# Ordering of the group-norm variance statistics among the tensor, vector and scalar engines

A Trainium2 kernel in raw Bass, reviewed for correctness before it was run.

## The reference

~~~python
import numpy as np
import jax
import jax.numpy as jnp
def _softmax(x, axis=-1):
    return jax.nn.softmax(x, axis=axis)
def _gelu(x):
    return jax.nn.gelu(x, approximate=True)
def _silu(x):
    return jax.nn.silu(x)
def _sigmoid(x):
    return jax.nn.sigmoid(x)
def _layernorm(x, axis=-1, eps=1e-5):
    m = jnp.mean(x, axis=axis, keepdims=True)
    v = jnp.var(x, axis=axis, keepdims=True)
    return (x - m) / jnp.sqrt(v + eps)
def _scatter_add(tgt, idx, src, axis=0):
    return tgt.at[idx].add(src)
def _segment_sum(src, seg, n):
    return jax.ops.segment_sum(src, seg, n)
kernel_name = 'mk_conv_preact_d1_conv_nchw64_bc1bca'
def setup_inputs(seed: int = 0):
    np.random.seed(seed)
    _w = jnp.asarray
    def _rec_inputs():
        import jax
        import jax.numpy as jnp
        _gk = jax.random.key(seed)
        x = -7.109e-05 + 0.9999 * jax.random.normal(jax.random.fold_in(_gk, 1), (16, 64, 256, 256), jnp.float32)
        return x
    x = _rec_inputs()
    def _L0_conv_setup():
        import jax, jax.numpy as jnp
        import numpy as np
        EPS = 1e-08
        QMAX = 127.0
        def _act_quant(x):
            xc = jnp.clip(x, -8.0, 8.0)
            s = jnp.maximum(jnp.max(jnp.abs(jax.lax.stop_gradient(xc))), EPS) / QMAX
            x_int = jnp.clip(jnp.round(xc / s), -QMAX, QMAX)
            return xc + jax.lax.stop_gradient(x_int * s - xc)
        def _weight_quant(w):
            s = jnp.maximum(jnp.mean(jnp.abs(w), axis=(1, 2, 3), keepdims=True), EPS)
            w_q = jnp.clip(jnp.round(w / s), -1.0, 1.0)
            return w + jax.lax.stop_gradient(w_q * s - w)
        key = jax.random.key(seed)
        k1, k2 = jax.random.split(key)
        x = jax.random.normal(k1, (16, 64, 256, 256), dtype=jnp.float32)
        w = jax.random.normal(k2, (64, 64, 1, 1), dtype=jnp.float32) * np.sqrt(2.0 / 64.0)
        return {'x': x, 'weight': w}
    _L0_conv_all = _L0_conv_setup()
    _L0_conv_in = {k: v for k, v in _L0_conv_all.items() if k in ('weight', )}
    del _L0_conv_all
    return {
        "x": x,
        "L0_conv_weight": _L0_conv_in["weight"],
    }
def reference(x, L0_conv_weight):
    import jax
    import jax.numpy as jnp
    def _L0_conv_ref(x, weight):
        import jax, jax.numpy as jnp
        import numpy as np
        EPS = 1e-08
        QMAX = 127.0
        def _act_quant(x):
            xc = jnp.clip(x, -8.0, 8.0)
            s = jnp.maximum(jnp.max(jnp.abs(jax.lax.stop_gradient(xc))), EPS) / QMAX
            x_int = jnp.clip(jnp.round(xc / s), -QMAX, QMAX)
            return xc + jax.lax.stop_gradient(x_int * s - xc)
        def _weight_quant(w):
            s = jnp.maximum(jnp.mean(jnp.abs(w), axis=(1, 2, 3), keepdims=True), EPS)
            w_q = jnp.clip(jnp.round(w / s), -1.0, 1.0)
            return w + jax.lax.stop_gradient(w_q * s - w)
        xq = _act_quant(x)
        wq = _weight_quant(weight)
        return jax.lax.conv_general_dilated(xq, wq, window_strides=(1, 1), padding=((0, 0), (0, 0)), lhs_dilation=(1, 1), rhs_dilation=(1, 1), dimension_numbers=('NCHW', 'OIHW', 'NCHW'), feature_group_count=1)
    def _gn(v, G=32, eps=1e-5):
        B_, C_, H_, W_ = v.shape
        g = v.reshape(B_, G, C_ // G, H_, W_)
        m = jnp.mean(g, axis=(2, 3, 4), keepdims=True)
        s = jnp.var(g, axis=(2, 3, 4), keepdims=True)
        return ((g - m) / jnp.sqrt(s + eps)).reshape(v.shape)
    def _ln_c(v, eps=1e-6):
        m = jnp.mean(v, axis=1, keepdims=True)
        s = jnp.var(v, axis=1, keepdims=True)
        return (v - m) / jnp.sqrt(s + eps)
    def _ln_t(v, eps=1e-5):
        m = jnp.mean(v, axis=-1, keepdims=True)
        s = jnp.var(v, axis=-1, keepdims=True)
        return (v - m) / jnp.sqrt(s + eps)
    def _to_tokens(v):
        B_, C_, H_, W_ = v.shape
        return v.reshape(B_, C_, H_ * W_).transpose(0, 2, 1)
    def _from_tokens(t, like):
        B_, C_, H_, W_ = like.shape
        return t.transpose(0, 2, 1).reshape(B_, C_, H_, W_)
    x = x + _L0_conv_ref(_gn(x), L0_conv_weight)
    return x
_drawn_inputs = setup_inputs
def setup_inputs(seed=0):
    import zlib
    import numpy as np
    out = dict(_drawn_inputs(seed))
    spreads = {}
    factors = {}
    for name, (base, spread) in spreads.items():
        noise = np.random.default_rng([zlib.crc32(name.encode()), seed]).standard_normal(out[name].shape)
        drawn = base * np.exp(spread * noise) if base else spread * noise
        out[name] = jnp.asarray(drawn.astype(out[name].dtype))
    for name, factor in factors.items():
        out[name] = (out[name] * factor).astype(out[name].dtype)
    return out
~~~

## The kernel before

This version failed with a data race:

~~~text
PsumBankConflict: PSUM bank conflict (core 0): PE WRITE(product) and the earlier DVE READ(product) both use PSUM bank 2, partitions 0-31, and nothing orders them: the earlier instruction is DVE instruction #149 and engine PE is only synchronized with DVE instructions through #148. Two engines may not access one 2048-byte PSUM bank within the same 32-partition quadrant at the same time, reads included and whether or not their bytes overlap (here partitions 0-127 on DVE and 0-127 on PE): the bank is one single-ported RAM per partition and the hardware does not arbitrate. On trn2 the NEFF runs to completion and NRT reports TRAINIUM_NC_ERROR_TYPE_PSUM_COLLISION (NRT_EXEC_COMPLETED_WITH_ERR, code 1004), a colliding read can return corrupted data and a colliding Activation or DVE write is mostly dropped; measured for every pairing of a PE write, an Activation read or write and a DVE read or write in one block, clean across quadrants and across banks. Order the two with a semaphore wait, or put them on different banks. (neuron-cc's scheduler fences such pairs, in a pass concourse does not run; Tile serializes the accesses to each PSUM bank.)
[cut]
~~~

~~~python
from contextlib import ExitStack
import concourse.bass as bass
from concourse import mybir
ALU = mybir.AluOpType
ACT = mybir.ActivationFunctionType
AX_X = mybir.AxisListType.X
F32 = mybir.dt.float32
BF16 = mybir.dt.bfloat16
I16 = mybir.dt.int16
P = 128
COLS = 4096
HALF = COLS // 2
KEPT = 5
RING1 = 7
RING2 = 8
SLOTS = RING1 + KEPT
TURN = 2 * RING1
PRE = 8
BANK = 512
GROUPS_NORM = 32
GN_EPS = 1e-5
QUANT_EPS = 1e-8
QMAX = 127.0
CLIP = 8.0
PIECES = 3
FOLD = PIECES * BANK
PLAIN = COLS - 2 * FOLD
def preact_quant_conv_kernel(nc: bass.Bass, x: bass.AP, weight: bass.AP, out: bass.AP):
    B, C, H, W = x.shape
    PIX = H * W
    CO = weight.shape[0]
    assert CO == C and 2 * C == P
    group_size = C // GROUPS_NORM * PIX
    TILES = B
    TC = C * PIX // (P * COLS)
    CHUNKS = TILES * TC
    N1 = CHUNKS - TC
    REST = TC - KEPT
    USES = REST + N1
    TURNS = (N1 - PRE) // TURN
    SHIFT = (-(USES - RING1)) % RING1
    KEPT_PART = KEPT * COLS // TURNS
    SOON = N1 + 1 - TURN
    EXTRA = 2
    HALVED = 2
    EARLY = min(SLOTS + KEPT, 2 * TC - 1)
    GC = P // (group_size // COLS)
    BLOCK1 = P // GC
    BLOCK2 = BLOCK1 // TC
    OWN = P // TC
    assert GC == 4 and BLOCK1 == 32 and BLOCK2 == 4 and OWN == GC * BLOCK2
    assert PRE + TURNS * TURN == N1 and TURNS * KEPT_PART == KEPT * COLS and KEPT_PART % BANK == 0
    assert TC < EARLY <= 2 * TC and TC == RING2 and REST <= RING1
    flat = x.rearrange("b c h w -> (b c h w)")
    x_chunks = flat.rearrange("(k p f) -> k p f", p=P, f=COLS)
    x_rows = flat.rearrange("(t p c f) -> t c p f", p=P, c=TC, f=COLS)
    out_rows = out.rearrange("b c h w -> (b c h w)").rearrange("(t p c f) -> t c p f", p=P, c=TC, f=COLS)
    w_rows = weight.rearrange("o i a b -> o (i a b)")
    with ExitStack() as ctx:
        def sb(name, shape, dt=F32):
            return ctx.enter_context(nc.sbuf_tensor(name, shape, dt))
        def sem(name):
            return ctx.enter_context(nc.semaphore(name))
        ring = sb("ring", [P, SLOTS, COLS])
        halves = ring[:, :, :].rearrange("p s (h f) -> p (s h) f", h=2)
        kept_parts = ring[:, RING1:SLOTS, :].rearrange("p s f -> p (s f)").rearrange("p (t e) -> p t e", e=KEPT_PART)
        levels = sb("levels", [P, 2, HALF], I16)
        ints = levels[:, :, :].bitcast(BF16)
        shared = levels[:, :, :].rearrange("p h f -> p (h f)").bitcast(F32)
        folded = [shared[:, n * BANK:(n + 1) * BANK] for n in range(PIECES)]
        first_sums = sb("first_sums", [P, TC])
        first_sum = sb("first_sum", [P, 1])
        first_sq_sums = sb("first_sq_sums", [P, REST + TURNS])
        first_sq_maxs = sb("first_sq_maxs", [P, REST + TURNS])
        tail_sum = sb("tail_sum", [P, 1])
        tail_max = sb("tail_max", [P, 1])
        eps = sb("eps", [P, 1])
        group_stats = sb("group_stats", [P, 2, N1 + 1])
        square_sums = sb("square_sums", [P, N1 + 1])
        square_maxs = sb("square_maxs", [P, N1 + 1])
        largest = sb("largest", [P, 1])
        largest_so_far = sb("largest_so_far", [P, 2])
        amax = sb("amax", [P, 8])
        by_row = sb("by_row", [P, 2, TILES - 1, TC])
        row_stats = sb("row_stats", [P, 2, TILES])
        act_affine = sb("act_affine", [P, 2, TILES])
        tile_affine = sb("tile_affine", [P, 2, 2, 1])
        out_scale = sb("out_scale", [P, 1])
        w_small = sb("w_small", [P, 4])
        w_lhsT = sb("w_lhsT", [P, P], BF16)
        ident = sb("ident", [P, P])
        neg_mean1 = sb("neg_mean1", [P, P])
        neg_mean2 = sb("neg_mean2", [P, P])
        pick = sb("pick", [P, P])
        own_chunk = sb("own_chunk", [P, TC])
        taken = [0]
        def small(cols):
            taken[0] += cols
            assert taken[0] <= HALF
            return shared[:, taken[0] - cols:taken[0]]
        w_dup = small(C)
        w_below = small(C)
        w_half = small(C // 2).bitcast(BF16)
        w_tern = small(P // 2).bitcast(BF16)
        ident_bf = small(P // 2).bitcast(BF16)
        in_block1 = small(P // BLOCK1)
        in_block2 = small(P // BLOCK2)
        heads1 = small(P // BLOCK1)
        parity = small(2)
        taken[0] = FOLD
        var_eps = small(N1 + 1)
        std = small(N1 + 1)
        work = small(2 * (N1 + 1)).rearrange("p (s n) -> p s n", s=2)
        product = ctx.enter_context(nc.psum_tensor("product", [P, 2, HALF], F32))
        banks = product[:, :, :].rearrange("p h (b n) -> p (h b) n", n=BANK)
        parts_ps = [banks[:, b, :] for b in range(2)]
        first_mean_ps = banks[:, 2, 0:1]
        w_ps = banks[:, 3, 0:P]
        pair_junk = product[:, 1, :]
        kept_squares = product[:, :, :].rearrange("p h f -> p (h f)")[:, 2 * HALF - KEPT_PART:2 * HALF]
        var_ps = banks[:, 2, 0:N1 + 1]
        picked_ps = banks[:, 3, 0:2 * (N1 + 1)]
        row_ps = banks[:, 0, 0:P]
        w_loaded = sem("w_loaded")
        filled = sem("filled")
        masked = sem("masked")
        masks_ready = sem("masks_ready")
        ident_ready = sem("ident_ready")
        matrices_ready = sem("matrices_ready")
        w_tern_ready = sem("w_tern_ready")
        w_transposed = sem("w_transposed")
        w_lhsT_ready = sem("w_lhsT_ready")
        kept_loaded = [sem(f"kept_loaded{c}") for c in range(KEPT)]
        first_summed = sem("first_summed")
        first_mean_made = sem("first_mean_made")
        first_mean_kept = sem("first_mean_kept")
        kept_squared = sem("kept_squared")
        first_merged = sem("first_merged")
        grouped = [sem(f"grouped{s}") for s in range(RING1)]
        x_folded = sem("x_folded")
        piece_summed = sem("piece_summed")
        part_made = sem("part_made")
        mean_kept = sem("mean_kept")
        squared = sem("squared")
        maxed = sem("maxed")
        var_made = sem("var_made")
        std_guess = sem("std_guess")
        rows_maxed = sem("rows_maxed")
        row_turned = sem("row_turned")
        picked = sem("picked")
        peak_kept = sem("peak_kept")
        amax_guess = sem("amax_guess")
        stats_ready = sem("stats_ready")
        quant_ready = sem("quant_ready")
        affine_ready = sem("affine_ready")
        vec_step = sem("vec_step")
        loaded = [sem(f"loaded{s}") for s in range(SLOTS)]
        tile_affine_set = sem("tile_affine_set")
        scaled = sem("scaled")
        clip_done = sem("clip_done")
        multiplied = sem("multiplied")
        combined = sem("combined")
        kept_stored = [sem(f"kept_stored{c}") for c in range(KEPT)]
        stored = [sem(f"stored{s}") for s in range(SLOTS)]
        def slot1(i):
            return (i + SHIFT) % RING1
        def loads1(i, t):
            first = [k for k in range(RING1) if slot1(k) == slot1(i)][0]
            return t * (16 * TURN // RING1) + 16 * ((i - first) // RING1 + 1)
        def slot2(t, c):
            if isinstance(t, int) and t * TC + c < EARLY:
                m = t * TC + c
                return RING1 + m if m < KEPT else m - KEPT
            return (c - EARLY + 2 * TC) % RING2
        def at_quarter(q):
            return slice(q % 2 * (HALF // 2), (q % 2 + 1) * (HALF // 2))
        def uses2(t, c):
            if isinstance(t, int) and t * TC + c < EARLY:
                return 1
            return t + ((c - EARLY) // RING2 + 2)
        block = ctx.enter_context(nc.Block())
        @block.sync
        def _(sp):
            for c in range(KEPT):
                sp.dma_start(ring[:, RING1 + c, :], x_rows[0, c]).then_inc(kept_loaded[c], 16)
            for i in range(REST):
                sp.dma_start(ring[:, slot1(i), :], x_rows[0, KEPT + i]).then_inc(grouped[slot1(i)], 16)
            def load1(g, t):
                i = REST + g
                if i >= RING1:
                    sp.wait_ge(maxed, t * TURN + (i - RING1 + 1))
                sp.dma_start(ring[:, slot1(i), :], x_chunks[t * TURN + (TC + g)]).then_inc(grouped[slot1(i)], 16)
            for g in range(PRE):
                load1(g, 0)
            with sp.Fori(0, TURNS) as t:
                for g in range(PRE, PRE + TURN):
                    load1(g, t)
            def load2(t, c):
                s = slot2(t, c)
                m = t * TC + c
                if isinstance(t, int) and m < SLOTS:
                    sp.wait_ge(maxed, USES - SLOTS + m + 1)
                elif isinstance(t, int) and m < EARLY:
                    sp.wait_ge(kept_stored[m - SLOTS], 32 if m - SLOTS < HALVED else 16)
                else:
                    sp.wait_ge(stored[s], 16 * (uses2(t, c) - 1))
                sp.dma_start(ring[:, s, :], x_rows[t, c]).then_inc(loaded[s], 16)
            for c in range(KEPT, TC):
                load2(0, c)
            for c in range(TC):
                load2(1, c)
            with sp.Fori(2, TILES) as t:
                for c in range(TC):
                    load2(t, c)
            for c in range(KEPT):
                sp.wait_ge(kept_stored[c], 32 if c < HALVED else 16)
            for s in range(RING1 + EARLY - SLOTS):
                last = max(m for m in range(KEPT, CHUNKS) if slot2(m // TC, m % TC) == s)
                sp.wait_ge(stored[s], 16 * uses2(last // TC, last % TC))
        @block.gpsimd
        def _(pool):
            pool.memset(own_chunk[:, :], 1.0).then_inc(filled, 1)
            pool.memset(in_block1, 1.0).then_inc(filled, 1)
            pool.memset(in_block2, 1.0).then_inc(filled, 1)
            pool.memset(heads1, 0.0).then_inc(filled, 1)
            pool.memset(ident[:, :], 0.0).then_inc(filled, 1)
            pool.memset(ident_bf, 0.0).then_inc(filled, 1)
            pool.memset(eps[:, :], GN_EPS).then_inc(filled, 1)
            pool.wait_ge(filled, 7)
            for m, width, n in ((ident[:, :], 1, P), (ident_bf, 1, P), (heads1, BLOCK1, P // BLOCK1)):
                pool.affine_select(out=m, in_=m, compare_op=ALU.not_equal, fill=1.0, base=0,
                                   pattern=[[-width, n]], channel_multiplier=1).then_inc(ident_ready, 1)
            tables = [(own_chunk[:, :], OWN), (in_block1, BLOCK1), (in_block2, BLOCK2)]
            for table, width in tables:
                pool.affine_select(out=table, in_=table, compare_op=ALU.is_ge, fill=0.0, base=0,
                                   pattern=[[-width, P // width]], channel_multiplier=1).then_inc(masked, 1)
            pool.wait_ge(masked, 3)
            for table, width in tables:
                pool.affine_select(out=table, in_=table, compare_op=ALU.is_ge, fill=0.0, base=width - 1,
                                   pattern=[[width, P // width]], channel_multiplier=-1).then_inc(masks_ready, 1)
            def fold(g, t):
                i = REST + g
                chunk = ring[:, slot1(i), :]
                pool.wait_ge(grouped[slot1(i)], loads1(i, t))
                for n in range(PIECES):
                    if isinstance(t, int) and t == 0 and g == 0:
                        pool.wait_ge(first_summed, 1)
                    elif n + 1 < PIECES:
                        pool.wait_ge(piece_summed, t * (TURN * (PIECES - 1)) + ((g - 1) * (PIECES - 1) + n + 1))
                    else:
                        pool.wait_ge(part_made, t * TURN + g)
                    a = PLAIN + n * BANK
                    pool.tensor_tensor(folded[n], chunk[:, a:a + BANK], chunk[:, a + FOLD:a + FOLD + BANK],
                                       ALU.add).then_inc(x_folded, 1)
            for g in range(PRE):
                fold(g, 0)
            with pool.Fori(0, TURNS) as t:
                for g in range(PRE, PRE + TURN):
                    fold(g, t)
        @block.scalar
        def _(act):
            for h in range(2):
                act.dma_start(w_dup[h:P:2, :], w_rows).then_inc(w_loaded, 16)
            def close(g, t):
                k = t * TURN + g
                act.wait_ge(part_made, k + 1)
                nc.scalar.activation(parts_ps[g % 2], parts_ps[g % 2], ACT.Copy,
                                     accum_out=group_stats[:, 0, bass.ds(k + 1, 1)]).then_inc(mean_kept, 1)
            def squares(g, t):
                k = t * TURN + g
                chunk = ring[:, slot1(REST + g), :]
                act.wait_ge(mean_kept, k + 1)
                nc.scalar.activation(chunk, chunk, ACT.Square, bias=group_stats[:, 0, bass.ds(k + 1, 1)],
                                     accum_out=square_sums[:, bass.ds(k + 1, 1)]).then_inc(squared, 1)
            def squares_of_last():
                act.wait_ge(mean_kept, N1)
                for h, total in ((0, square_sums[:, N1:N1 + 1]), (1, tail_sum[:, :])):
                    part = halves[:, 2 * slot1(USES - 1) + h, :]
                    nc.scalar.activation(part, part, ACT.Square, bias=group_stats[:, 0, N1:N1 + 1],
                                         accum_out=total).then_inc(squared, 1)
            def squares_of_rest(i):
                chunk = ring[:, slot1(i), :]
                act.wait_ge(first_mean_kept, 1)
                nc.scalar.activation(chunk, chunk, ACT.Square, bias=group_stats[:, 0, 0:1],
                                     accum_out=first_sq_sums[:, i:i + 1]).then_inc(squared, 1)
            def squares_of_kept(j):
                nc.scalar.activation(kept_squares, kept_parts[:, bass.ds(j, 1), :], ACT.Square,
                                     bias=group_stats[:, 0, 0:1],
                                     accum_out=first_sq_sums[:, bass.ds(j + REST, 1)]).then_inc(kept_squared, 1)
            def roots(n, first, cols):
                act.wait_ge(var_made, n)
                nc.scalar.activation(std[:, first:first + cols], var_ps[:, first:first + cols], ACT.Sqrt,
                                     scale=-1.0, bias=eps[:, :]).then_inc(std_guess, 1)
            act.wait_ge(filled, 7)
            nc.scalar.activation(amax[:, 7:8], eps[:, :], ACT.Sqrt)
            for i in range(REST):
                squares_of_rest(i)
            close(0, 0)
            for g in range(PRE):
                close(g + 1, 0)
                squares(g, 0)
                if g == 1:
                    squares_of_kept(0)
            with act.Fori(0, TURNS - 1) as t:
                for g in range(PRE, PRE + TURN):
                    close(g + 1, t)
                    squares(g, t)
                    if g == PRE + 1:
                        squares_of_kept(t + 1)
            for g in range(PRE, PRE + TURN - 2):
                close(g + 1, TURNS - 1)
                squares(g, TURNS - 1)
                if g == PRE + 4:
                    roots(1, 0, SOON)
            squares(PRE + TURN - 2, TURNS - 1)
            close(PRE + TURN - 1, TURNS - 1)
            squares_of_last()
            roots(2, SOON, TURN)
            act.wait_ge(peak_kept, 1)
            nc.scalar.activation(amax[:, 1:2], amax[:, 0:1], ACT.Sqrt).then_inc(amax_guess, 1)
            act.wait_ge(quant_ready, 1)
            def store(t, c):
                s = slot2(t, c)
                done = kept_stored[c] if isinstance(t, int) and t == 0 and c < KEPT else stored[s]
                act.wait_ge(combined, EXTRA + t * (2 * TC) + 2 * (c + 1))
                act.dma_start(out_rows[t, c], ring[:, s, :]).then_inc(done, 16)
            def store_half(c, h):
                act.wait_ge(combined, 2 * (h + 1) if c == 0 else EXTRA + 2 * c + (h + 1))
                act.dma_start(out_rows[0, c][:, h * HALF:(h + 1) * HALF],
                              halves[:, 2 * slot2(0, c) + h, :]).then_inc(kept_stored[c], 16)
            act.wait_ge(kept_loaded[0], 16)
            for q in range(4):
                nc.scalar.activation(levels[:, q // 2, at_quarter(q)], halves[:, 2 * slot2(0, 0) + q // 2, at_quarter(q)],
                                     ACT.Identity, bias=act_affine[:, 1, 0:1],
                                     scale=act_affine[:, 0, 0:1]).then_inc(scaled, 1)
            store_half(0, 0)
            for c in range(1, TC):
                s = slot2(0, c)
                if c < KEPT:
                    act.wait_ge(kept_loaded[c], 16)
                else:
                    act.wait_ge(loaded[s], 16)
                for h in range(2):
                    act.wait_ge(multiplied, EXTRA + (2 * c + h - 1))
                    nc.scalar.activation(levels[:, h, :], halves[:, 2 * s + h, :], ACT.Identity,
                                         bias=act_affine[:, 1, 0:1], scale=act_affine[:, 0, 0:1]).then_inc(scaled, 1)
                    if c == 1:
                        store_half(h, 1 - h)
                    elif c == 2 and h == 0:
                        store_half(1, 1)
                if c > 2:
                    store(0, c - 1)
            act.wait_ge(affine_ready, 1)
            def row_tile(t):
                for c in range(TC):
                    a = c // (TC // 2)
                    if c % (TC // 2) == 0:
                        nc.scalar.activation(tile_affine[:, a, :, :], act_affine[:, :, bass.ds(t, 1)],
                                             ACT.Copy).then_inc(tile_affine_set, 1)
                        act.wait_ge(tile_affine_set, t * 2 + (a - 1))
                    s = slot2(t, c)
                    act.wait_ge(loaded[s], 16 * uses2(t, c))
                    for h in range(2):
                        act.wait_ge(multiplied, t * (2 * TC) + (EXTRA + 2 * c + h - 1))
                        nc.scalar.activation(levels[:, h, :], halves[:, 2 * s + h, :], ACT.Identity,
                                             bias=tile_affine[:, a, 1, :],
                                             scale=tile_affine[:, a, 0, :]).then_inc(scaled, 1)
                    if c > 0:
                        store(t, c - 1)
                    else:
                        store(t - 1, TC - 1)
            row_tile(1)
            with act.Fori(2, TILES) as t:
                row_tile(t)
            store(TILES - 1, TC - 1)
        @block.vector
        def _(dve):
            steps = [0]
            def then(instruction):
                steps[0] += 1
                instruction.then_inc(vec_step, 1)
                dve.wait_ge(vec_step, steps[0])
            dve.wait_ge(ident_ready, 3)
            nc.vector.tensor_scalar(pick[:, :].rearrange("p (k j e) -> p k j e", k=TC, j=GC),
                                    heads1.rearrange("p (k j e) -> p k j e", k=1, e=1)
                                    .broadcast_to([P, TC, GC, BLOCK2]),
                                    1.0, None, ALU.mult).then_inc(matrices_ready, 1)
            then(nc.vector.tensor_reduce(parity, ident[:, :].rearrange("p (i h) -> p h i", h=2), AX_X, ALU.add))
            dve.wait_ge(masks_ready, 3)
            for m, table, width in ((neg_mean1, in_block1, BLOCK1), (neg_mean2, in_block2, BLOCK2)):
                nc.vector.tensor_scalar(m[:, :].rearrange("p (q e) -> p q e", e=width),
                                        table.rearrange("p (q e) -> p q e", e=1).broadcast_to([P, P // width, width]),
                                        -1.0 / group_size, None, ALU.mult).then_inc(matrices_ready, 1)
            dve.wait_ge(w_loaded, 32)
            then(nc.vector.tensor_reduce(w_small[:, 0:1], w_dup, AX_X, ALU.add, apply_absolute_value=True))
            then(nc.vector.tensor_scalar(w_small[:, 1:2], w_small[:, 0:1], 1.0 / C, QUANT_EPS, ALU.mult, ALU.max))
            then(nc.vector.tensor_scalar(w_small[:, 2:3], w_small[:, 1:2], 0.5, None, ALU.mult))
            then(nc.vector.tensor_scalar(w_small[:, 3:4], w_small[:, 1:2], -0.5, None, ALU.mult))
            then(nc.vector.tensor_scalar(w_below, w_dup, w_small[:, 3:4], None, ALU.is_lt))
            then(nc.vector.scalar_tensor_tensor(w_half, w_dup, w_small[:, 2:3], w_below, ALU.is_gt, ALU.subtract))
            nc.vector.tensor_tensor(w_tern.rearrange("p (i h) -> p i h", h=2),
                                    w_half.rearrange("p (i h) -> p i h", h=1).broadcast_to([P, C, 2]),
                                    parity.rearrange("p (i h) -> p i h", i=1).broadcast_to([P, C, 2]),
                                    ALU.mult).then_inc(w_tern_ready, 1)
            dve.wait_ge(w_transposed, 1)
            nc.vector.tensor_copy(w_lhsT[:, :], w_ps).then_inc(w_lhsT_ready, 1)
            for c in range(TC):
                if c < KEPT:
                    s = RING1 + c
                    dve.wait_ge(kept_loaded[c], 16)
                else:
                    s = slot1(c - KEPT)
                    dve.wait_ge(grouped[s], loads1(c - KEPT, 0))
                then(nc.vector.scalar_tensor_tensor(pair_junk, halves[:, 2 * s, :], 0.0, halves[:, 2 * s + 1, :],
                                                    ALU.add, ALU.add, accum_out=first_sums[:, c:c + 1]))
            nc.vector.tensor_reduce(first_sum[:, :], first_sums[:, :], AX_X, ALU.add).then_inc(first_summed, 1)
            dve.wait_ge(first_mean_made, 1)
            nc.vector.tensor_copy(group_stats[:, 0, 0:1], first_mean_ps).then_inc(first_mean_kept, 1)
            def maxima(g, t):
                k = t * TURN + g
                dve.wait_ge(squared, k + (REST + 1))
                nc.vector.tensor_reduce(square_maxs[:, bass.ds(k + 1, 1)], ring[:, slot1(REST + g), :], AX_X,
                                        ALU.max).then_inc(maxed, 1)
            def maxima_of_rest(i):
                dve.wait_ge(squared, i + 1)
                nc.vector.tensor_reduce(first_sq_maxs[:, i:i + 1], ring[:, slot1(i), :], AX_X,
                                        ALU.max).then_inc(maxed, 1)
            def maxima_of_kept(j):
                dve.wait_ge(kept_squared, j + 1)
                return nc.vector.tensor_reduce(first_sq_maxs[:, bass.ds(j + REST, 1)], kept_squares, AX_X, ALU.max)
            half_rstd = group_stats[:, 1, :]
            rstd_square = work[:, 1, :]
            def statistics(n, first, cols):
                at = slice(first, first + cols)
                dve.wait_ge(var_made, n)
                nc.vector.tensor_scalar(var_eps[:, at], var_ps[:, at], -1.0, GN_EPS, ALU.mult, ALU.add)
                dve.wait_ge(std_guess, n)
                then(nc.vector.reciprocal(work[:, 0, at], std[:, at]))
                then(nc.vector.tensor_tensor(work[:, 1, at], work[:, 0, at], var_eps[:, at], ALU.mult))
                then(nc.vector.tensor_tensor(work[:, 0, at], work[:, 1, at], std[:, at], ALU.add))
                then(nc.vector.reciprocal(half_rstd[:, at], work[:, 0, at]))
                nc.vector.tensor_tensor(rstd_square[:, at], half_rstd[:, at], half_rstd[:, at],
                                        ALU.mult).then_inc(stats_ready, 1)
                dve.wait_ge(stats_ready, n)
            def largest_of(n, first, cols):
                at = slice(first, first + cols)
                then(nc.vector.tensor_tensor(work[:, 0, at], square_maxs[:, at], rstd_square[:, at], ALU.mult))
                then(nc.vector.tensor_reduce(largest_so_far[:, n:n + 1], work[:, 0, at], AX_X, ALU.max))
            for i in range(REST):
                maxima_of_rest(i)
            for g in range(PRE):
                maxima(g, 0)
                if g == 1:
                    maxima_of_kept(0)
            with dve.Fori(0, TURNS - 1) as t:
                for g in range(PRE, PRE + TURN):
                    maxima(g, t)
                    if g == PRE + 1:
                        maxima_of_kept(t + 1)
            for g in range(PRE, PRE + TURN - 1):
                maxima(g, TURNS - 1)
                if g == PRE:
                    nc.vector.tensor_reduce(square_sums[:, 0:1], first_sq_sums[:, :], AX_X,
                                            ALU.add).then_inc(first_merged, 1)
                    then(nc.vector.tensor_reduce(square_maxs[:, 0:1], first_sq_maxs[:, :], AX_X, ALU.max))
                elif g == PRE + 6:
                    statistics(1, 0, SOON)
                    largest_of(0, 0, SOON)
            last_slot = slot1(USES - 1)
            dve.wait_ge(squared, USES)
            then(nc.vector.tensor_reduce(square_maxs[:, N1:N1 + 1], halves[:, 2 * last_slot, :], AX_X, ALU.max))
            dve.wait_ge(squared, USES + 1)
            statistics(2, SOON, TURN)
            largest_of(1, SOON, TURN)
            then(nc.vector.tensor_reduce(largest_so_far[:, 0:1], largest_so_far[:, :], AX_X, ALU.max))
            nc.vector.tensor_reduce(tail_max[:, :], halves[:, 2 * last_slot + 1, :], AX_X, ALU.max).then_inc(maxed, 1)
            dve.wait_ge(maxed, USES)
            nc.vector.scalar_tensor_tensor(largest[:, :], tail_max[:, :], rstd_square[:, N1:N1 + 1],
                                           largest_so_far[:, 0:1], ALU.mult, ALU.max).then_inc(rows_maxed, 1)
            own = own_chunk[:, :].rearrange("p (t k) -> p t k", t=1).broadcast_to([P, TILES - 1, TC])
            dve.wait_ge(picked, 1)
            def own_rows(i):
                at = picked_ps[:, i * (N1 + 1) + 1:(i + 1) * (N1 + 1)].rearrange("p (t k) -> p t k", k=TC)
                return nc.vector.tensor_tensor(by_row[:, i, :, :], at, own, ALU.mult)
            own_rows(0)
            dve.wait_ge(row_turned, 1)
            then(nc.vector.tensor_reduce(amax[:, 2:3], row_ps, AX_X, ALU.max))
            nc.vector.tensor_scalar(amax[:, 0:1], amax[:, 2:3], 0.25 * CLIP * CLIP, 0.25 * QUANT_EPS * QUANT_EPS,
                                    ALU.min, ALU.max).then_inc(peak_kept, 1)
            then(own_rows(1))
            dve.wait_ge(peak_kept, 1)
            dve.wait_ge(amax_guess, 1)
            then(nc.vector.reciprocal(amax[:, 3:4], amax[:, 1:2]))
            then(nc.vector.scalar_tensor_tensor(amax[:, 4:5], amax[:, 3:4], amax[:, 0:1], amax[:, 1:2],
                                                ALU.mult, ALU.add))
            then(nc.vector.reciprocal(amax[:, 5:6], amax[:, 4:5]))
            then(nc.vector.tensor_scalar(act_affine[:, 0, 0:1], half_rstd[:, 0:1], amax[:, 5:6], 2.0 * QMAX,
                                         ALU.mult, ALU.mult))
            nc.vector.tensor_tensor(act_affine[:, 1, 0:1], act_affine[:, 0, 0:1], group_stats[:, 0, 0:1],
                                    ALU.mult).then_inc(quant_ready, 1)
            then(nc.vector.tensor_scalar(out_scale[:, :], amax[:, 4:5], 1.0 / QMAX, w_small[:, 1:2],
                                         ALU.mult, ALU.mult))
            def affine_of_rest():
                then(nc.vector.tensor_reduce(row_stats[:, :, 1:TILES], by_row[:, :, :, :], AX_X, ALU.add))
                then(nc.vector.tensor_scalar(act_affine[:, 0, 1:TILES], row_stats[:, 1, 1:TILES], amax[:, 5:6], 2.0 * QMAX,
                                             ALU.mult, ALU.mult))
                nc.vector.tensor_tensor(act_affine[:, 1, 1:TILES], act_affine[:, 0, 1:TILES], row_stats[:, 0, 1:TILES],
                                        ALU.mult).then_inc(affine_ready, 1)
            def quantise(h, u, at=slice(0, HALF)):
                dve.wait_ge(scaled, u + 1)
                nc.vector.tensor_scalar(ints[:, h, at], levels[:, h, at], QMAX, -QMAX,
                                        ALU.min, ALU.max).then_inc(clip_done, 1)
            def combine(s, h, u, at=slice(0, HALF)):
                dve.wait_ge(multiplied, u + 1)
                part = halves[:, 2 * s + h, at]
                nc.vector.scalar_tensor_tensor(part, product[:, h, at], out_scale[:, :], part,
                                               ALU.mult, ALU.add).then_inc(combined, 1)
            quantise(0, 0, at_quarter(0))
            for q in range(4):
                if q < 3:
                    quantise((q + 1) // 2, q + 1, at_quarter(q + 1))
                else:
                    quantise(0, 4)
                combine(slot2(0, 0), q // 2, q, at_quarter(q))
            def row_tile(t, first=0, last=False):
                for c in range(first, TC):
                    for h in range(2):
                        u = t * (2 * TC) + (EXTRA + 2 * c + h)
                        if not (last and c + 1 == TC and h == 1):
                            quantise(1 - h, u + 1)
                        combine(slot2(t, c), h, u)
                    if isinstance(t, int) and t == 0 and c == 3:
                        affine_of_rest()
            row_tile(0, first=1)
            row_tile(1)
            with dve.Fori(2, TILES - 1) as t:
                row_tile(t)
            row_tile(TILES - 1, last=True)
        @block.tensor
        def _(pe):
            pe.wait_ge(matrices_ready, 3)
            pe.wait_ge(w_tern_ready, 1)
            pe.matmul(w_ps, w_tern, ident_bf, start=True, stop=True).then_inc(w_transposed, 1)
            def part(g, t):
                i = REST + g
                if not (isinstance(t, int) and t == 0 and g < 2):
                    pe.wait_ge(mean_kept, t * TURN + (g - 1))
                pe.wait_ge(grouped[slot1(i)], loads1(i, t))
                for n in range(PLAIN // BANK):
                    pe.matmul(parts_ps[g % 2], neg_mean1[:, :], ring[:, slot1(i), n * BANK:(n + 1) * BANK],
                              start=(n == 0), stop=False)
                for n in range(PIECES):
                    pe.wait_ge(x_folded, t * (TURN * PIECES) + (g * PIECES + n + 1))
                    pe.matmul(parts_ps[g % 2], neg_mean1[:, :], folded[n], start=False,
                              stop=(n + 1 == PIECES)).then_inc(piece_summed if n + 1 < PIECES else part_made, 1)
            pe.wait_ge(first_summed, 1)
            pe.matmul(first_mean_ps, neg_mean2[:, :], first_sum[:, :], start=True, stop=True).then_inc(first_mean_made, 1)
            for g in range(PRE):
                part(g, 0)
            with pe.Fori(0, TURNS - 1) as t:
                for g in range(PRE, PRE + TURN):
                    part(g, t)
            for g in range(PRE, PRE + TURN):
                part(g, TURNS - 1)
                if g == PRE + 3:
                    pe.wait_ge(first_merged, 1)
                    pe.matmul(var_ps[:, 0:1], neg_mean2[:, :], square_sums[:, 0:1], start=True, stop=True)
                    pe.wait_ge(squared, REST + SOON - 1)
                    pe.matmul(var_ps[:, 1:SOON], neg_mean1[:, :], square_sums[:, 1:SOON],
                              start=True, stop=True).then_inc(var_made, 1)
            pe.wait_ge(squared, USES + 1)
            pe.matmul(var_ps[:, SOON:N1 + 1], neg_mean1[:, :], square_sums[:, SOON:N1 + 1], start=True, stop=False)
            pe.matmul(var_ps[:, N1:N1 + 1], neg_mean1[:, :], tail_sum[:, :], start=False, stop=True).then_inc(var_made, 1)
            pe.wait_ge(stats_ready, 2)
            pe.matmul(picked_ps, pick[:, :], group_stats[:, :, :].rearrange("p s n -> p (s n)"),
                      start=True, stop=True).then_inc(picked, 1)
            pe.wait_ge(rows_maxed, 1)
            pe.matmul(row_ps, largest[:, :].broadcast_to([P, P]), ident[:, :], start=True, stop=True).then_inc(row_turned, 1)
            pe.wait_ge(w_lhsT_ready, 1)
            def unit(u, h, first, cols, used):
                pe.wait_ge(clip_done, u + 1)
                if used is not None:
                    pe.wait_ge(combined, used)
                for n in range(first, first + cols):
                    mm = pe.matmul(product[:, h, n * BANK:(n + 1) * BANK], w_lhsT[:, :],
                                   ints[:, h, n * BANK:(n + 1) * BANK], start=True, stop=True)
                mm.then_inc(multiplied, 1)
            for q in range(4):
                unit(q, q // 2, q % 2 * 2, 2, None)
            def row_tile(t, first=0):
                for c in range(first, TC):
                    for h in range(2):
                        u = t * (2 * TC) + (EXTRA + 2 * c + h)
                        unit(u, h, 0, HALF // BANK, u - 1)
            row_tile(0, first=1)
            with pe.Fori(1, TILES) as t:
                row_tile(t)
_INS = ['x', 'L0_conv_weight']
_OUTS = [((16, 64, 256, 256), 'float32')]
def kernel(**inputs):
    import numpy as _np
    import concourse.bacc as _bacc
    from concourse import mybir as _mybir
    from concourse.bass_utils import run_bass_kernel_spmd as _run
    nc = _bacc.Bacc("TRN2", target_bir_lowering=False, num_devices=1)
    arrays, args = {}, []
    for name in _INS:
        a = _np.ascontiguousarray(inputs[name])
        arrays[f"in_{name}_dram"] = a
        args.append(nc.dram_tensor(f"in_{name}_dram", a.shape, _mybir.dt.from_np(a.dtype), kind="ExternalInput").ap())
    for i, (shape, dtype) in enumerate(_OUTS):
        dt = _mybir.dt.from_np(_np.dtype(dtype))
        args.append(nc.dram_tensor(f"out_{i}_dram", shape, dt, kind="ExternalOutput").ap())
    preact_quant_conv_kernel(nc, *args)
    r = _run(nc, [arrays], core_ids=[0])
    return r.results[0]["out_0_dram"]
~~~

## The change

The variance columns in `var_ps` are produced in two batches: the first `SOON` columns while chunks still stream, and the last `TURN` after the final chunk. The change makes the tensor engine wait for the first batch's statistics before it writes the second batch into the same PSUM bank. It also fences the vector engine's copy of the variance out of PSUM.

~~~diff
--- before.py
+++ after.py
@@ -432,9 +432,9 @@
             rstd_square = work[:, 1, :]
             def statistics(n, first, cols):
                 at = slice(first, first + cols)
                 dve.wait_ge(var_made, n)
-                nc.vector.tensor_scalar(var_eps[:, at], var_ps[:, at], -1.0, GN_EPS, ALU.mult, ALU.add)
+                then(nc.vector.tensor_scalar(var_eps[:, at], var_ps[:, at], -1.0, GN_EPS, ALU.mult, ALU.add))
                 dve.wait_ge(std_guess, n)
                 then(nc.vector.reciprocal(work[:, 0, at], std[:, at]))
                 then(nc.vector.tensor_tensor(work[:, 1, at], work[:, 0, at], var_eps[:, at], ALU.mult))
                 then(nc.vector.tensor_tensor(work[:, 0, at], work[:, 1, at], std[:, at], ALU.add))
@@ -567,8 +567,9 @@
                     pe.matmul(var_ps[:, 0:1], neg_mean2[:, :], square_sums[:, 0:1], start=True, stop=True)
                     pe.wait_ge(squared, REST + SOON - 1)
                     pe.matmul(var_ps[:, 1:SOON], neg_mean1[:, :], square_sums[:, 1:SOON],
                               start=True, stop=True).then_inc(var_made, 1)
+            pe.wait_ge(stats_ready, 1)
             pe.wait_ge(squared, USES + 1)
             pe.matmul(var_ps[:, SOON:N1 + 1], neg_mean1[:, :], square_sums[:, SOON:N1 + 1], start=True, stop=False)
             pe.matmul(var_ps[:, N1:N1 + 1], neg_mean1[:, :], tail_sum[:, :], start=False, stop=True).then_inc(var_made, 1)
             pe.wait_ge(stats_ready, 2)
~~~

## The check

The check is the build for the chip, then a run in the instruction-level simulator with its race detector on. The run must end, and the outputs must be finite and agree with the reference within bounds. The ways it can end:

A. it passes
B. a data race: two accesses to the same memory (SBUF, PSUM or DRAM) that nothing orders, a PSUM bank conflict among them
C. a semaphore race: a wait that different increments can meet, or an increment or clear that is not ordered with a wait and can change what the wait sees
D. deadlock or hang: instructions wait on each other for ever, whether the build finds the cycle, the simulator stops, or the run times out
E. NaN or inf turns up in an output or on the way
F. wrong values: finite, but they differ from the reference by more than the check allows
G. a read of memory that was never written or still holds another tile's data, or an access out of bounds
H. the build refuses the kernel: no space, an operand or instruction that the hardware rules do not allow, or a check of the builder such as low-precision accumulation
I. the chip stops the program with an error

## The review, before the run

Sizes: TC = 8, CHUNKS = 128, N1 = 120, REST = 3, USES = 123, TURNS = 8, TURN = 14, SOON = 107. `var_ps` is 121 columns of bank 2, on all four quadrants.

**The reported conflict.** Counting vector instructions through the last turn puts `maxima(14)` at #148. #149 is then the `var_eps` tensor_scalar of `statistics(1, 0, SOON)`. The tensor engine reached #148 only indirectly: the load of g = 21 waits on `maxed`, and that load feeds the last squares. The new `pe.wait_ge(stats_ready, 1)` is met by the final tensor_tensor of `statistics(1)`. The vector engine issues that instruction only after waiting on #149 through `then`. The write of `var_ps[:, SOON:N1 + 1]` is now ordered behind that read.

**Deadlock.** `statistics(1)` needs `var_made` 1, sent after part g = PRE+3, and `std_guess` 1, sent by the scalar engine after `squares(12)`. Neither depends on the new wait, which follows every `part`. The later `pe.wait_ge(stats_ready, 2)` is unaffected. Safe.

**Counts.** `squared` ends at 3 + 119 + 2 = 124 = USES + 1. `stats_ready` ends at 2, from one engine. `then` keeps `vec_step` and `steps[0]` equal, since no call to it lies inside a `Fori`. Safe.

**Scalar and vector reads of bank 2, first batch.** `roots(1, 0, SOON)` follows `squares(12)` on the scalar engine. The vector engine reads only after `maxima(14)`, which waits for `squared` ≥ 112 + 4 = 116. That increment comes from `squares(14)`, later in scalar order than `roots(1)`. The two reads are ordered.

**Scalar and vector reads of bank 2, second batch.** This place deserves the least trust.
- The scalar engine runs `squares_of_last()` and then `roots(2, SOON, TURN)`. That does `act.wait_ge(var_made, n)` and reads `var_ps[:, 107:121]` for Sqrt.
- The vector engine runs `dve.wait_ge(squared, USES + 1)` and then `statistics(2, SOON, TURN)`. That does `dve.wait_ge(var_made, n)` and reads the same columns.
- `squared` 124 comes from `squares_of_last`, which precedes `roots(2)`, so it says nothing about the Sqrt. Both reads are released by the same `var_made` increment.
- `dve.wait_ge(std_guess, n)` stands after the vector read, and the scalar engine does not wait for that vector read before its own read. Neither read is ordered before the other.

The Trainium skill, page "PSUM — Partial Sum Buffer", says that scalar and vector accesses to one bank and quadrant collide even when both are reads. The earlier tool message says the same: "reads included". That earlier report concerned the second batch's tensor write, which precedes these two reads. The old run therefore says nothing in their favour. The added `then` fences the read only afterwards, and the added tensor wait concerns only the first batch. Moving `dve.wait_ge(std_guess, n)` above the tensor_scalar would order the pair.

**Other banks.** Banks 0 and 1 alternate between tensor and scalar under `part_made` and `mean_kept`. `kept_squares` fills banks 3–7, and its reuse is ordered through the ring's `maxed` waits. `picked_ps` (bank 3) and `row_ps` (bank 0) are read before `clip_done` lets `unit` overwrite them. In the main phase `combined` ≥ u − 1 covers the same half's previous read. No fault found.

**Accumulation.** The second batch's `start=True` on bank 2 clears written bits, not the first 107 columns. The `tail_sum` matmul then adds to column 120, which has just been written. Correct.

**SBUF.** `var_eps`, `std` and `work` occupy shared columns 1536–2019. The folded pieces use 0–1535, so they are disjoint. `levels` overwrites the area only after `quant_ready`.

**Numerics.** No arithmetic changes, and NaN is unlikely.

Chances: A 5%, B 89%, C 1%, D 1%, E 0.5%, F 2%, G 0.5%, H 0.5%, I 0.5%.

Forecast: B

## The result

The version failed with a data race.

~~~text
PsumBankConflict: PSUM bank conflict (core 0): DVE READ(product) and the earlier Activation READ(product) both use PSUM bank 2, partitions 0-31, and nothing orders them: the earlier instruction is Activation instruction #257 and engine DVE is only synchronized with Activation instructions through #256. Two engines may not access one 2048-byte PSUM bank within the same 32-partition quadrant at the same time, reads included and whether or not their bytes overlap (here partitions 0-127 on Activation and 0-127 on DVE): the bank is one single-ported RAM per partition and the hardware does not arbitrate. On trn2 the NEFF runs to completion and NRT reports TRAINIUM_NC_ERROR_TYPE_PSUM_COLLISION (NRT_EXEC_COMPLETED_WITH_ERR, code 1004), a colliding read can return corrupted data and a colliding Activation or DVE write is mostly dropped; measured for every pairing of a PE write, an Activation read or write and a DVE read or write in one block, clean across quadrants and across banks. Order the two with a semaphore wait, or put them on different banks. (neuron-cc's scheduler fences such pairs, in a pass concourse does not run; Tile serializes the accesses to each PSUM bank.)
Prior Instruction I-901 : ACT Activation wait:S[var_made]>=2 out=[dt.float32@levels_set+1764:[[2048, 128], [1, 14]]] in=[dt.float32@product_set+1131:[[4096, 128], [1, 14]], dt.float32@eps_set:[[1, 128], [1, 1]], -1, 0] func=ActivationFunctionType.Sqrt  update:S[std_guess]++1
Current Instruction I-1444 : DVE TensorScalarPtr wait:S[var_made]>=2 out=[dt.float32@levels_set+1643:[[2048, 128], [1, 14]]] in=[dt.float32@product_set+1131:[[4096, 128], [1, 14]], -1, 0.00001] op0=AluOpType.mult reverse0=False op1=AluOpType.add reverse1=False apply_transpose=False is_tensor_scalar_addr=False is_scalar_tensor_tensor=False is_tensor_tensor_scan=False negate_second_output=False  update:S[vec_step]++1
~~~

## The repair

A later version passed the same check. Against the failing version:

~~~diff
--- before.py
+++ after.py
@@ -432,9 +432,8 @@
             rstd_square = work[:, 1, :]
             def statistics(n, first, cols):
                 at = slice(first, first + cols)
-                dve.wait_ge(var_made, n)
+                dve.wait_ge(std_guess, n)
                 then(nc.vector.tensor_scalar(var_eps[:, at], var_ps[:, at], -1.0, GN_EPS, ALU.mult, ALU.add))
-                dve.wait_ge(std_guess, n)
                 then(nc.vector.reciprocal(work[:, 0, at], std[:, at]))
                 then(nc.vector.tensor_tensor(work[:, 1, at], work[:, 0, at], var_eps[:, at], ALU.mult))
                 then(nc.vector.tensor_tensor(work[:, 0, at], work[:, 1, at], std[:, at], ALU.add))
~~~

## Why

**The fault.** In the second batch, two engines read the same columns of PSUM bank 2 and nothing orders one read before the other.

- The scalar engine, in `roots(2, SOON, TURN)`, runs `act.wait_ge(var_made, n)`. It then takes the Sqrt of `var_ps[:, first:first + cols]` and increments `std_guess`.
- The vector engine, in `statistics(2, SOON, TURN)`, runs `dve.wait_ge(var_made, n)`. It then reads `var_ps[:, at]` in the `var_eps` tensor_scalar.
- `dve.wait_ge(std_guess, n)`, the only wait that would place the vector read after the Sqrt, stands one line too late.

With TC = 8, N1 = 120, TURN = 14 and SOON = 107, both reads cover columns 107 to 120 of `var_ps`. Bank 2 begins at element 1024 of `product`, so the first column is 1024 + 107 = 1131. That is `product_set+1131` with 14 columns, which the tool prints for both instructions. Both also show `wait:S[var_made]>=2`, so a single increment from the tensor engine releases both.

**The numbers in the message.** On the scalar engine, count the two weight DMA starts, the early Sqrt, three squares of the rest and `close(0, 0)`. Then add 17 instructions for the PRE trips, 7 × 29 for the loop and 12 × 2 + 1 for the unrolled part with `roots(1)`. `squares` and `close` for the last pair add two, and `squares_of_last` adds two. That makes 256, and `roots(2)` is #257.

Before `statistics(2)` the vector engine has waited for `squared` ≥ USES + 1 = 124, which the second half of `squares_of_last` supplies. So it is synchronized through #256, as reported. The scalar engine does not wait for the vector read either.

**The first batch** runs the same code without this gap. `roots(1)` follows `squares(12)` of the last turn. `statistics(1)` follows `maxima(14)`, whose `squared` wait needs `squares(14)`, later in scalar order than `roots(1)`.

**The repair.** Replacing `dve.wait_ge(var_made, n)` with `dve.wait_ge(std_guess, n)`, ahead of the read, removes the race. The Sqrt increments `std_guess`, so the vector read starts after the scalar read has finished. The `var_made` wait can go, because the Sqrt itself waited for `var_made` n. The tensor write, the scalar read and the vector read now form a chain. This is a real ordering, so it cures the conflict rather than silencing the check. Dropping the old `std_guess` wait after the read merely avoids a duplicate of the new one.

**The earlier change.** `pe.wait_ge(stats_ready, 1)` and the `then` around the tensor_scalar answer the first report, a tensor write against vector read #149. In the failing run both new readers had already been released by `var_made` 2, which comes after that write, and the tool no longer objected to the write. Neither line orders the scalar and vector reads, which were unordered in the code before the change too. The repaired version keeps both.

**Not settled.** No run shows whether the `then` is needed beside the `stats_ready` wait. A version that keeps the `var_made` wait and only moves the `std_guess` wait up was not run.

## On a chip

It could do harm. The Trainium skill's PSUM page reports that a scalar read and a vector read of one bank and quadrant raise a collision error when they overlap, end the run with status 1004, and mostly return wrong data, with a smaller share wrong for smaller footprints. Whether these two 14-column reads would overlap on a chip was not run.

## The review in hindsight

The review forecast B and named the exact pair. The deciding step was to ask what each vector wait really covered: "`squared` 124 comes from `squares_of_last`, which precedes `roots(2)`, so it says nothing about the Sqrt." It then saw that `dve.wait_ge(std_guess, n)` came after the read. It also treated the two batches separately, finding the first ordered through `squares(14)` and the second not, and it treated two reads of one bank as a conflict.

Its proposed fix, moving the `std_guess` wait above the tensor_scalar, matches the repair except that the repair also drops the `var_made` wait. The later passing run agrees with the places it called safe.

## What to carry to other kernels

When one PSUM bank conflict is fixed, list every access to that bank by every engine and check each cross-engine pair, reads against reads included; the tool's report named one pair and the next run named another. Two consumers on different engines released by the same producer semaphore are ordered by it after the producer but not against each other. Where one consumer's completion signal is what orders the pair, the other's wait for that signal must stand before its own PSUM access. Check each call of a shared helper separately, since surrounding waits may order one call and not the next.
